# A change to a kernel

A Trainium2 kernel in raw Bass. Each change is traced through the code before it is run; then its result is given, and at the end why.

## The inputs

From the reference program:

~~~python
kernel_name = 'mk_prb_d1_jaxref_r8_047af4'
~~~

The reference program's inputs, by name, type and shape:

~~~text
L0_attn_x: float32 [2, 1024, 128]
L0_attn_qkv_w: float32 [384, 128]
L0_attn_qkv_b: float32 [384]
L0_attn_out_w: float32 [128, 128]
L0_attn_out_b: float32 [128]
L0_ffn_ew: float32 [6, 3]
L0_ffn_act_w: float32 [6]
L0_ffn_We: float32 [20, 128, 128]
L0_ffn_be: float32 [20, 128]
L0_ffn_Wq: float32 [6, 128, 128]
L0_ffn_Wk: float32 [6, 128, 128]
L0_ffn_Wv: float32 [6, 128, 128]
L0_ffn_Wo: float32 [6, 128, 128]
L0_ffn_ln_g: float32 [128]
L0_ffn_ln_b: float32 [128]
~~~

## The kernel

This version passes the check below. Parts that the changes do not touch are left out, as marked.

~~~python
import concourse.bass as bass
from concourse import mybir
# ... lines 3 to 8 stand in the diff
D = 128
NB, S = 2, 1024
T = NB * S
TT = T // 128
TB = S // 128
CH = 512
NCH = S // CH
HA, DA = 16, 8
HB, DB = 8, 16
NODES, PREV = 6, 5
# ... lines 19 to 35 stand in the diff
        n = min(c + 1, PREV)
        out.append(((first + n - 1, first, first + n // 2), (c, c - n + 1, c - n + 1 + n // 2)))
        first += n
    return out
KEY_TILES = {"A": [[0], [1, 7], [2, 6], [3, 5], [4]], "B": [[j] for j in range(TB)]}
N_TILES = {kind: len(KEY_TILES[kind]) for kind in "AB"}
N_PROBS = {"A": 5, "B": 4}
MT_SLOT = {"A": 1, "B": 3}
def key_tiles(kind, i):
    out, at = [], 0
    for j in KEY_TILES[kind][i]:
        q0 = 128 * j if kind == "A" else 0
        out.append((j, at, q0))
        at += S - q0
    return out
def query_tiles(kind, i):
    if kind == "B":
        return [(i, 0, S)]
    return [(TB - 1 - j, at, at + S - q0) for j, at, q0 in key_tiles(kind, i)]
def width(kind, i):
    return query_tiles(kind, i)[-1][2]
def pieces(kind, i):
    return [(lo, min(lo + CH, width(kind, i))) for lo in range(0, width(kind, i), CH)]
def last_tile(kind, g):
    return [j for tiles in KEY_TILES[kind] for j in tiles if kind == "B" or 128 * j < GQ * (g + 1)][-1]
# ... lines 61 to 72 left out
KINDS = ["A0", "AL", "AZ", "B0", "BL", "BE", "T"]
# ... lines 74 to 95 left out
class Count:
    def __init__(self, **per):
        self.per = {k: per.get(k, 0) for k in KINDS}
    def before(self, kind, r):
        n = sum(self.per[x] * TIMES[x] for x in KINDS[:KINDS.index(kind)])
        return n + r * self.per[kind] if TIMES[kind] > 1 and self.per[kind] else n
    def after(self, kind, r):
        return self.before(kind, r) + self.per[kind]
def pieces_before(kind, k):
    return sum(N_PIECES[kind_at(kind, u, 2)] for u in range(k) if kind_at(kind, u, 2))
def steps_before(kind, k, lag):
    return sum(N_TILES[kind_at(kind, u, lag)] for u in range(k) if kind_at(kind, u, lag))
PHASES = Count(A0=1, AL=1, AZ=1, B0=1, BL=1, BE=1)
PIECES = Count(**{k: pieces_before(k, STEPS[k]) for k in KINDS})
MAXIMA = Count(**{k: steps_before(k, UP, 0) for k in KINDS if k != "T"})
ADDED = Count(**{k: steps_before(k, STEPS[k], 2) for k in KINDS})
PREPS = Count(AZ=1, B0=1, BL=1)
PREP_STEPS = Count(**{k: len(EXTRA[k]) for k in ("AZ", "B0", "BL")})
NODE_PHASES = Count(BL=1)
NORMS = Count(B0=NB, BL=1, BE=1, T=1)
# ... lines 116 to 122 stand in the diff
    return ADDED.before(kind, r) + steps_before(kind, k + 3, 2)
def piece_no(kind, k, j):
    which = kind_at(kind, k, 2)
    return pieces_before(kind, k) + sum(len(pieces(which, t)) for t in range(j))
def prep_no(kind, what, w):
    return [v for _, v in sorted(EXTRA[kind].items())].index((what, w)) + 1
def dual_attention_kernel(nc, x, w_qk, w_va, w_oa, b_a, out_b, cos, sin, ew, act_w, we_t, we_q,
                          be, wq, wk, wv, wo, ln_g, ln_b, out):
    ctx = ExitStack()
    with ctx:
        def sb(name, shape, dt=F32):
            return ctx.enter_context(nc.sbuf_tensor(name, shape, dt))
        def pb(name, shape, dt=F32):
# ... lines 136 to 151 stand in the diff
        vtok_b = sb("vtok_b", [128, NB * TB * D])
        comp = sb("comp", [128, NODES * 5 * D])
        cur = sb("cur", [128, 4 * D])
        cur_bias = sb("cur_bias", [128, 3])
        bias_b = sb("bias_b", [128, NODES * 3])
        w_a = sb("w_a", [128, 6 * D])
        bias_a = sb("bias_a", [128, 5])
        ctx_a = sb("ctx_a", [128, T])
        table = sb("table", [128, 2 * S])
# ... lines 161 to 179 stand in the diff
        be_sb = sb("be_sb", [128, NODES * 3])
        vbias = sb("vbias", [128, NODES * 3])
        row_o = sb("row_o", [1, 128])
# ... lines 183 to 189 left out
        zeros = sb("zeros", [128, CH])
        fin = sb("fin", [128, T])
        raw_w = srcT[:, 2 * T:5 * T]
        we_t_sb = raw_w[:, 0:NODES * 3 * D]
        we_q_sb = raw_w[:, NODES * 3 * D:NODES * 4 * D]
        w4_sb = raw_w[:, NODES * 4 * D:NODES * 8 * D]
        xn = fin
        exps = {"B": probs, "A": probs + [rec_b]}
        s1 = [pb(f"s1_{n}", [128, S]) for n in range(2)]
        s2 = [pb(f"s2_{n}", [128, CH]) for n in range(2)]
# ... lines 200 to 212 stand in the diff
         xa_done, fin_ps, fin_sb, fin_stats, fin_pow, out_ready, stored) = [sem(n) for n in sems.split()]
        x_in = [sem(f"x_in{n}") for n in range(NB)]
        qk_in = [sem(f"qk_in{n}") for n in range(RING)]
        mrow_in = [sem(f"mrow_in{n}") for n in range(RING)]
        ctx_out = [sem(f"ctx_out{n}") for n in range(2)]
# ... lines 218 to 223 stand in the diff
                return
            eng.wait_ge(s, value)
        def walk(eng, phase):
            phase("A0", 0, 0, 0)
# ... lines 228 to 231 left out
            with eng.Fori(1, NODES) as c:
# ... lines 233 to 244 left out
        def _(sp):
            xt = x.rearrange("(t p) d -> p t d", p=128)
            def load_x(h):
                sp.dma_start(xtok[:, h * S:(h + 1) * S].rearrange("p (t d) -> p t d", d=D),
                             xt[:, h * TB:(h + 1) * TB, :]).then_inc(x_in[h], 16)
# ... lines 250 to 252 left out
            sp.dma_start(bias_a[:, :], b_a).then_inc(wa_in, 16)
# ... lines 254 to 262 left out
            sp.dma_start(we_q_sb.rearrange("p (n d) -> p n d", n=NODES),
                         we_q.rearrange("n p d -> p n d")).then_inc(wb_in, 16)
            for n, w in enumerate((wq, wk, wv, wo)):
                sp.dma_start(w4_sb[:, n * NODES * D:(n + 1) * NODES * D].rearrange("p (n d) -> p n d", n=NODES),
# ... lines 267 to 293 stand in the diff
                dims, slot = (DA, DB)[which == "B"], k % RING
# ... lines 295 to 305 stand in the diff
            def store(n):
                t0, tiles = FINISH[n]
                sp.wait_ge(out_ready, n + 1)
# ... lines 309 to 312 left out
            def read_before(kind, r, b, which_of, what):
                which, heads, width = ("A", HA, DA) if kind == "B0" else ("B", HB, DB)
                cols = heads * S // 128
                for n in which_of:
# ... lines 317 to 323 left out
                    dst = ctx_a[:, n * S:(n + 1) * S] if which == "A" else ctx_b
# ... lines 325 to 327 left out
            def spread_reciprocals(kind, r, b):
                which, heads, width = ("A", HA, DA) if kind == "B0" else ("B", HB, DB)
# ... lines 330 to 335 left out
                for n, batch in enumerate(norm_batches(kind, b)):
                    dst = table[:, n * S:(n + 1) * S] if which == "A" else rec_b[:, :]
                    src = rec_dram[which][bass.ds(batch, 1), :, :].rearrange("o h n -> (o h) n")
                    sp.dma_start(dst, src.unsqueeze(1).broadcast_to([heads, width, S])).then_inc(rec_in, 16)
            def phase(kind, r, c, b):
                ph = PHASES.before(kind, r)
                for k in range(STEPS[kind]):
# ... lines 343 to 350 left out
                    if k in READ_AT.get(kind, {}):
                        for s in ctx_out if k == 2 else ():
                            sp.wait_ge(s, 16 * (UP // 2) * ph)
                        sp.wait_ge(prep_ps, PREP_STEPS.before(kind, r))
                        if kind == "T":
                            sp.wait_ge(fin_ps, 2)
                        read_before(kind, r, b, READ_AT[kind][k], "sums")
                    if k == SPREAD_AT.get(kind):
# ... lines 359 to 373 stand in the diff
                        sp.dma_start(vsrc[:, :], srcT[:, bass.ds((c + 1) // 2 * T + b * S, S)]
                                     ).then_inc(vsrc_in, 16)
# ... lines 376 to 382 stand in the diff
                        store(0)
            walk(sp, phase)
            for n in range(1, len(FINISH)):
                store(n)
# ... lines 387 to 393 stand in the diff
            pl = nc.gpsimd
            pl.memset(ident[:, :], 0.0).then_inc(pool_const, 1)
            pl.memset(mask_q[:, :], 0.0).then_inc(pool_const, 1)
            pl.memset(mask_k[:, :], 0.0).then_inc(pool_const, 1)
            pool.wait_ge(pool_const, 3)
            pl.affine_select(out=ident[:, :], in_=ident[:, :], pattern=[[-1, 128]], compare_op=ALU.not_equal,
                             fill=1.0, base=0, channel_multiplier=1).then_inc(pool_const, 1)
            pl.memset(power[:, :], -0.5).then_inc(pool_const, 1)
            pool.wait_ge(pool_const, 5)
            pl.tensor_copy(ident_h[:, :], ident[:, :]).then_inc(pool_const, 1)
            for n in range(NB):
                pool.wait_ge(ln_stats, n + 1)
                pl.tensor_tensor(rstd[:, n * TB:(n + 1) * TB], rstd[:, n * TB:(n + 1) * TB],
                                 power[:, n * TB:(n + 1) * TB], ALU.pow).then_inc(ln_pow, 1)
            pl.affine_select(out=mask_q[:, :], in_=mask_q[:, :], pattern=[[-1, 128]], compare_op=ALU.is_ge,
                             fill=MASKED, base=0, channel_multiplier=1).then_inc(pool_const, 1)
            pl.affine_select(out=mask_k[:, :], in_=mask_k[:, :], pattern=[[1, 128]], compare_op=ALU.is_ge,
# ... lines 411 to 442 stand in the diff
                    u = UP * ph + k
                    if kind_at(kind, k, 1):
                        v, nm, mp = u - 1, neg_max[(k - 1) % 2], mparts[(k - 1) % 2]
                        pool.wait_ge(max_done, MAXIMA.before(kind, r) + (steps_before(kind, k, 0) if k else 0))
                        need(pool, mt_ready, v - 1)
                        pl.tensor_tensor(mp[:, 0:TB], nm[:, :], zeros[:, 0:TB], ALU.add).then_inc(max_parts, 1)
                        pool.wait_ge(max_parts, 4 * v + 1)
                        pl.tensor_tensor(mres[:, :], nm[:, :], mp[:, 0:TB], ALU.subtract).then_inc(max_parts, 1)
                        pool.wait_ge(max_parts, 4 * v + 2)
                        pl.tensor_tensor(mp[:, TB:2 * TB], mres[:, :], zeros[:, 0:TB], ALU.add).then_inc(max_parts, 1)
                        pool.wait_ge(max_parts, 4 * v + 3)
                        pl.tensor_tensor(mp[:, 2 * TB:3 * TB], mres[:, :], mp[:, TB:2 * TB],
                                         ALU.subtract).then_inc(max_parts, 1)
                    if kind != "T":
                        which = kind[0]
                        dims = (DA, DB)[which == "B"]
# ... lines 459 to 461 left out
                        if kind in ("A0", "AL") and k == 0:
                            pool.wait_ge(va_sb, TT // 4 if kind == "AL" else TB // 4)
                        if which == "B":
                            pool.wait_ge(v_ready, NCH * PREPS.before(kind, r))
                        src = (vtok_a, vtok_b)[which == "B"][:, :].rearrange("p (t d) -> p t d", d=D)
                        pl.tensor_copy(vs[k % RING][:, :, 0:dims],
                                       src[:, bass.ds(batch * TB, TB), bass.ds(head * dims, dims)]
                                       ).then_inc(vs_ready, 1)
                    if kind == "A0" and k == 0:
                        pool.wait_ge(bias_used, 4)
                        xt3 = xtok[:, :].rearrange("p (t d) -> p t d", d=D)
                        pl.tensor_tensor(xt3, xt3, lnb[:, :].unsqueeze(1).broadcast_to([128, TT, D]), ALU.add
# ... lines 474 to 480 stand in the diff
                        pool.wait_ge(bias_used, 2)
                        pl.tensor_copy(cur[:, 0:2 * D], comp[:, 0:2 * D]).then_inc(cur_ready, 1)
                        pl.tensor_copy(cur_bias[:, 0:2], bias_b[:, 0:2]).then_inc(cur_ready, 1)
                    if kind == "BL" and k == 0:
                        pool.wait_ge(mrow_sb, u - 1)
                        pl.tensor_tensor(cur[:, 0:2 * D], comp[:, bass.ds(c * 5 * D, 2 * D)], zeros[:, 0:2 * D],
                                         ALU.add).then_inc(cur_ready, 1)
                        pl.tensor_copy(cur[:, 2 * D:4 * D], comp[:, bass.ds(c * 5 * D - 2 * D, 2 * D)]
                                       ).then_inc(cur_ready, 1)
                        pl.tensor_copy(cur_bias[:, 0:2], bias_b[:, bass.ds(c * 3, 2)]).then_inc(cur_ready, 1)
                        pl.tensor_copy(cur_bias[:, 2:3], bias_b[:, bass.ds(c * 3 - 1, 1)]).then_inc(cur_ready, 1)
                    if kind == "T" and k == 0:
                        deviations(0)
                    if k == NORM_AT.get(kind):
                        pool.wait_ge(rec_in, 16 * NORMS.after(kind, r))
                        pool.wait_ge(ctx_in, 16 * (S // GQ) * NORMS.after(kind, r))
                        if kind == "B0":
                            for n in range(NB):
                                pl.tensor_tensor(ctx_a[:, n * S:(n + 1) * S], ctx_a[:, n * S:(n + 1) * S],
                                                 table[:, n * S:(n + 1) * S], ALU.mult).then_inc(ctx_ready, 1)
                        else:
# ... lines 502 to 516 stand in the diff
        @block.scalar
        def _(act):
            def transposed(g):
                act.wait_ge(xt_ps, g + 1)
# ... lines 521 to 531 stand in the diff
            def products(n):
                for w in range(3):
                    act.wait_ge(comp_ps, n + 1)
                    nc.scalar.activation(comp[:, (5 * n + w) * D:(5 * n + w + 1) * D],
                                         half[n % 4][:, w * D:(w + 1) * D], ACT.Copy,
                                         scale=ewb[:, 3 * n + w:3 * n + w + 1]).then_inc(comp_sb, 1)
            transposed(0)
            transposed(1)
            for n in range(2 * NCH):
                high_part(n)
# ... lines 542 to 548 stand in the diff
            for g in range(TB // 4):
                values_a(g)
            for n in range(2, NODES):
                products(n)
            def phase(kind, r, c, b):
                ph = PHASES.before(kind, r)
                for k in range(STEPS[kind]):
                    u = UP * ph + k
                    for i in range(TURNS[kind]):
                        if i == MT_SLOT[which_turns(kind)] + 1 and kind_at(kind, k, 1):
# ... lines 559 to 561 left out
                            nc.scalar.copy(mrows[(k - 1) % 2][:, :], misc_rows).then_inc(mrow_sb, 1)
                        which = kind_at(kind, k, 2)
                        j = step_at(kind, which, i)
                        if j is not None:
                            x0 = PIECES.before(kind, r) + piece_no(kind, k, j)
# ... lines 567 to 569 left out
                            for n, (lo, hi) in enumerate(pieces(which, j)):
                                bank = (piece_no(kind, k, j) + n) % 2
                                act.wait_ge(s2_ready, x0 + n + 1)
                                nc.scalar.activation(buf[:, lo:hi], s2[bank][:, 0:hi - lo], ACT.Exp,
                                                     scale=scale).then_inc(exp_done, 1)
                        if i == 0 and kind_at(kind, k, 3):
                            act.wait_ge(pv_done, added(kind, r, k - 3))
                            need(act, ctx_out[(k - 3) % 2], 16 * ((UP // 2) * ph + (k - 3) // 2))
# ... lines 578 to 585 stand in the diff
            def extra(kind, r, c, b, ph, what, w):
                preps = PREPS.before(kind, r)
                steps = PREP_STEPS.before(kind, r) + (prep_no(kind, what, w) if kind in PREPARES else 0)
                if what == "node":
                    act.wait_ge(prep_ps, steps)
                    act.wait_ge(cur_ready, CUR_FIRST + CUR_COPIES.after(kind, r))
                    nc.scalar.activation(srcT[:, bass.ds(c * T + b * S + w * CH, CH)], misc[:, :], ACT.Identity,
                                         bias=cur_bias[:, 2:3]).then_inc(node_ready, 1)
                elif what in ("q", "k"):
# ... lines 595 to 601 stand in the diff
                elif what == "v":
                    act.wait_ge(prep_ps, steps)
                    need(act, vs_ready, UP * ph)
                    nc.scalar.copy(vtok_b[:, bass.ds(b * TB * D + w * CH, CH)], misc[:, :]).then_inc(v_ready, 1)
                elif what == "va":
                    act.wait_ge(va_ps, w + 1)
                    nc.scalar.copy(vtok_a[:, w * CH:(w + 1) * CH], misc[:, :]).then_inc(va_sb, 1)
                elif what == "fin":
                    act.wait_ge(fin_ps, w + 1)
                    nc.scalar.copy(fin[:, w * CH:(w + 1) * CH], misc[:, :]).then_inc(fin_sb, 1)
            walk(act, phase)
            for w in range(NCH):
                act.wait_ge(fin_ps, NCH + w + 1)
                nc.scalar.copy(fin[:, S + w * CH:S + (w + 1) * CH], (misc, s2[0])[w][:, :]).then_inc(fin_sb, 1)
        @block.vector
        def _(dve):
            ve = nc.vector
            order = [0]
            def after(ins):
                order[0] += 1
                ins.then_inc(dve_order, 1)
                dve.wait_ge(dve_order, order[0])
            def moments(src, t0, tiles):
                for t in range(t0, t0 + tiles):
                    last = ve.bn_stats(stats[:, 6 * t:6 * t + 6], src[:, t * D:(t + 1) * D])
                after(last)
                for t in range(t0, t0 + tiles):
# ... lines 629 to 635 stand in the diff
                moments(xtok, n * TB, TB)
                ve.tensor_scalar_add(rstd[:, n * TB:(n + 1) * TB], mv[:, 2 * n * TB + 1:2 * (n + 1) * TB:2], EPS_A
                                     ).then_inc(ln_stats, 1)
            for t in range(TT):
                if t % TB == 0:
                    dve.wait_ge(ln_pow, t // TB + 1)
                ve.tensor_scalar(xn[:, t * D:(t + 1) * D], xtok[:, t * D:(t + 1) * D], mv[:, 2 * t:2 * t + 1],
                                 rstd[:, t:t + 1], ALU.subtract, ALU.mult).then_inc(xn_ready, 1)
            def turn(m, bank):
                n, h = m // 2, m % 2
# ... lines 646 to 667 stand in the diff
                                 actb[:, n:n + 1], None, ALU.mult)
                last = ve.tensor_scalar(comp[:, (5 * n + 4) * D:(5 * n + 5) * D], we_q_sb[:, n * D:(n + 1) * D],
                                        ewb[:, 3 * n:3 * n + 1], None, ALU.mult)
            last.then_inc(wo_ready, 1)
            def biases(w):
                dve.wait_ge(bias_ps, w + 1)
                if w == 0:
                    ve.tensor_tensor(vbias[:, :], misc[:, 0:3 * NODES], ewb[:, :], ALU.mult).then_inc(bias_used, 1)
                    dve.wait_ge(bias_used, 1)
# ... lines 677 to 679 left out
                elif w == 1:
                    ve.tensor_tensor(bias_b[:, 2:3 * NODES:3], misc[:, 0:NODES], bias_b[:, 2:3 * NODES:3],
                                     ALU.add).then_inc(bias_used, 1)
                elif w == 2:
                    ve.tensor_tensor(row_o[:, :], misc[0:1, 0:128], row_o[:, :], ALU.add)
                    ve.tensor_copy(row_n[:, :], misc[0:1, 128:256]).then_inc(bias_used, 1)
# ... lines 686 to 694 left out
            def finish(n):
                t0, tiles = FINISH[n]
                dve.wait_ge(fin_pow, n + 1)
                for t in range(t0, t0 + tiles):
                    last = ve.tensor_scalar(fin[:, t * D:(t + 1) * D], fin[:, t * D:(t + 1) * D], mv[:, 2 * t:2 * t + 1],
# ... lines 700 to 705 left out
            def phase(kind, r, c, b):
                ph = PHASES.before(kind, r)
# ... lines 708 to 710 left out
                for k in range(STEPS[kind]):
                    u = UP * ph + k
                    for i in range(TURNS[kind]):
                        if kind != "T":
# ... lines 715 to 718 left out
                            for t, lo, hi in query_tiles(kind[0], i):
                                last = ve.tensor_reduce(neg_max[k % 2][:, t:t + 1], s1[n % 2][:, lo:hi], AX.X,
# ... lines 721 to 749 left out
        def _(pe):
            te = nc.tensor
            def mm(dst, lhsT, rhs, start=True, stop=True):
                return te.matmul(dst, lhsT, rhs, start=start, stop=stop)
# ... lines 754 to 818 left out
            def context(which, u, i, k, exp_no):
# ... lines 820 to 823 left out
                for j, at, q0 in key_tiles(which, i):
                    for g in range(q0 // GQ, S // GQ):
                        lo, hi = max(g * GQ, q0), (g + 1) * GQ
                        last = te.matmul(cps[g * VW:(g + 1) * VW, lo - g * GQ:GQ], vs[k % RING][:, j, :],
# ... lines 828 to 831 left out
            def release(kind, r, what, w):
                preps = PREPS.before(kind, r)
# ... lines 834 to 852 left out
            def extra(kind, r, c, b, what, w):
# ... lines 854 to 860 left out
                elif what in ("q", "k"):
# ... lines 862 to 865 left out
                    at = (c // PREV if op else c) * T + b * S + w * CH
                    mm(misc[:, :], cur[:, op * D:(op + 1) * D], srcT[:, bass.ds(at, CH)]).then_inc(prep_ps, 1)
                elif what == "v":
                    pe.wait_ge(vsrc_in, 16 * PREPS.after(kind, r))
                    for t in range(4):
                        last = mm(misc[:, t * D:(t + 1) * D], vsrc[:, w * CH + t * 128:w * CH + (t + 1) * 128],
# ... lines 872 to 880 left out
                elif what == "xa":
                    pe.wait_ge(ctx_ready, NB)
                    for t in range(4):
                        last = mm(misc[:, t * D:(t + 1) * D], ctx_a[:, (4 * w + t) * 128:(4 * w + t + 1) * 128],
                                  w_a[:, 5 * D:6 * D])
                    last.then_inc(xa_ps, 1)
                else:
                    pe.wait_ge(ctx_ready, NORMS.after(kind, r))
                    last_node(0, w, misc, ("skip", "context"))
            def last_node(batch, w, bank, terms):
                at = (5 * (NODES - 1)) * D
                for t in range(4 * w, 4 * w + 4):
                    dst, tok = bank[:, t % 4 * D:(t % 4 + 1) * D], slice(t * 128, (t + 1) * 128)
                    src = (NODES - 1) * T + batch * S + t * 128
                    if "skip" in terms:
                        mm(dst, srcT[:, src:src + 128], comp[:, at + 4 * D:at + 5 * D],
                           start="context" in terms or t % 4 == 0, stop=False)
                        mm(dst, ones_row[:, :], row_n[:, :], start=False, stop=False)
                    if "context" in terms:
                        last = mm(dst, ctx_b[:, tok], comp[:, at + 3 * D:at + 4 * D], start=False,
# ... lines 901 to 906 stand in the diff
                    u = UP * ph + k
# ... lines 908 to 950 stand in the diff
                        elif j:
                            context(which, u - 2, j - 1, k - 2, PIECES.before(kind, r) + piece_no(kind, k, j))
                        if i == MT_SLOT[which_turns(kind)] and kind_at(kind, k, 1):
                            pe.wait_ge(max_parts, 4 * u)
                            bank_free(kind, r, k, i, False)
                            te.transpose(misc_rows, mparts[(k - 1) % 2][:, :], ident_h[:, :]).then_inc(mt_ready, 1)
# ... lines 957 to 960 left out
            pe.wait_ge(fin_sb, NCH)
# ... lines 962 to 1008 left out
~~~

## The check

Each version is built for the chip and then run in the instruction-level simulator with its race detector on. The run must end, and the outputs must be finite and agree with the reference within bounds. A version can fail by a data race, a semaphore race, a deadlock, NaN or inf, wrong values, a read of memory that it has not written, or a refusal by the build. The simulator fills memory that was never written with NaN and refuses most reads of bytes that still belong to an earlier tile. The race detector takes semaphore waits and drains, with what follows from them, as order. Queue order serves between TensorE's matmuls and transposes, except in the row-tile case below; on another engine it does not order a compute instruction's write after an earlier compute instruction's read, whatever the distance. It also counts as data races, when nothing orders them, two engines on one PSUM bank and 32-partition quadrant, reads included; two matmuls from different row tiles of one tiling mode into one bank and quadrant; and two Pool instructions in which different Q7 cores both read or both write the same 16 partitions, the cores being counted from each operand's start partition. A wait on an engine's compute instruction covers its earlier compute instructions. Most reads of SBUF or PSUM bytes last written under another tensor's name are refused, padding included.

## Change 1, to the kernel above

~~~diff
--- before.py
+++ after.py
@@ -3,6 +3,7 @@
 from contextlib import ExitStack
 F32 = mybir.dt.float32
 BF16 = mybir.dt.bfloat16
+FR = mybir.dt.float32r
 ACT = mybir.ActivationFunctionType
 ALU = mybir.AluOpType
 AX = mybir.AxisListType
@@ -19,17 +20,19 @@
 UP = 8
 RING = 4
 STAGES = 4
-KROW = 96
-MROW = KROW
-KALL = KROW + 3
+KROW = 48
+HALF = 64
+MROW = HALF + KROW
+KALL = MROW + 3
 GQ = 256
 VW = 32
 LROW = 16
 SCALE_A, SCALE_B = DA ** -0.5, DB ** -0.5
 EPS_A, EPS_B = 1e-5, 1e-6
 MASKED = -1e30
-Q_ROWS = [(0, 3, 1), (3, 6, 2), (4, 5, 1)]
-K_ROWS = [(2, 5, 1), (1, 6, 4), (0, 1, 1)]
+TERMS = 3
+Q_ROWS = [(0, 2, 1), (2, 3, 1)]
+K_ROWS = [(0, 3, 2), (1, 2, 1)]
 def edges():
     first, out = 0, []
     for c in range(NODES):
@@ -116,7 +119,7 @@
 CUR_COPIES = Count(BL=4)
 CUR_FIRST = 2
 FINISH = [(0, TB), (TB, TB // 2), (TB + TB // 2, TB // 2)]
-N_CONST = 10 + 2 * RING
+N_CONST = 17 + 2 * RING
 def added(kind, r, k):
     if k < -3:
         return ADDED.before(kind, r) - (N_TILES[kind_at(kind, 0, 3)] if kind_at(kind, 0, 3) else 0)
@@ -136,16 +139,16 @@
             return ctx.enter_context(nc.psum_tensor(name, shape, dt))
         def sem(name):
             return ctx.enter_context(nc.semaphore(name))
-        qk_dram = {"A": nc.dram_tensor("dram_qk_a", (2, 6, NB * HA * DA, S), BF16).ap(),
-                   "B": nc.dram_tensor("dram_qk_b", (2, 6, NB * HB * DB, S), BF16).ap()}
+        qk_dram = {"A": nc.dram_tensor("dram_qk_a", (2, TERMS, NB * HA * DA, S), F32).ap(),
+                   "B": nc.dram_tensor("dram_qk_b", (2, TERMS, NB * HB * DB, S), F32).ap()}
         raw_dram = {"A": nc.dram_tensor("dram_raw_a", (NB * HA, 128, GQ), F32).ap(),
                     "B": nc.dram_tensor("dram_raw_b", (NB * HB, 128, GQ), F32).ap()}
         rec_dram = {"A": nc.dram_tensor("dram_rec_a", (NB, HA, S), F32).ap(),
                     "B": nc.dram_tensor("dram_rec_b", (NB, HB, S), F32).ap()}
         srcT = sb("srcT", [128, NODES * T])
         xtok = sb("xtok", [128, TT * D])
-        qs = [sb(f"qs{s}", [128, S], BF16) for s in range(RING)]
-        ks = [sb(f"ks{s}", [128, S], BF16) for s in range(RING)]
+        qs = [sb(f"qs{s}", [128, S], FR) for s in range(RING)]
+        ks = [sb(f"ks{s}", [128, S], FR) for s in range(RING)]
         vs = [sb(f"vs{s}", [128, TB, VW]) for s in range(RING)]
         probs = [sb(f"probs{s}", [128, S]) for s in range(N_PROBS["B"])]
         vtok_a = sb("vtok_a", [128, TT * D])
@@ -161,19 +164,22 @@
         ctx_b = sb("ctx_b", [128, S])
         rec_b = sb("rec_b", [128, S])
         vsrc = sb("vsrc", [128, S])
+        rope = [vsrc[:, s * CH:(s + 1) * CH] for s in range(2)]
         full = [sb(f"full{s}", [128, CH]) for s in range(STAGES)]
-        parts = [sb(f"parts{s}", [128, 3, CH], BF16) for s in range(STAGES)]
+        high = [sb(f"high{s}", [128, CH], FR) for s in range(STAGES)]
         csb = [sb(f"csb{s}", [128, GQ]) for s in range(2)]
         neg_max = [sb(f"neg_max{s}", [128, TB]) for s in range(2)]
         mres = sb("mres", [128, TB])
         mparts = [sb(f"mparts{s}", [128, 3 * TB], BF16) for s in range(2)]
-        mrows = [sb(f"mrows{s}", [3 * TB, 128], BF16) for s in range(2)]
+        mrows = [sb(f"mrows{s}", [3 * TB, 128], FR) for s in range(2)]
         sums = sb("sums", [128, 4 * 64])
-        rope = [sb(f"rope{s}", [128, CH]) for s in range(2)]
         ident = sb("ident", [128, 128])
         ident_h = sb("ident_h", [128, 128], BF16)
         mask_q = sb("mask_q", [128, 128], BF16)
         mask_k = sb("mask_k", [128, 128], BF16)
+        swap_h = sb("swap_h", [128, 128], BF16)
+        swap_q = sb("swap_q", [128, 128], BF16)
+        swap_k = sb("swap_k", [128, 128], BF16)
         ones_row = sb("ones_row", [1, 128])
         ewb = sb("ewb", [128, NODES * 3])
         actb = sb("actb", [128, NODES])
@@ -200,13 +206,13 @@
         cps = pb("cps", [128, CH])
         misc = pb("misc", [128, CH])
         sems = ("wqk_in wa_in wb_in dve_const pool_const ln_stats ln_pow xn_ready xt_ps xt_sb dve_order rot_ps rot_done "
-                "rope_full rope_hi rope_res rope_mid a_low va_ps va_sb comp_ps comp_sb wo_ready bias_ps bias_used x_ready "
+                "rope_full rope_hi rope_low va_ps va_sb comp_ps comp_sb wo_ready bias_ps bias_used x_ready "
                 "cur_ready s1_ready max_done max_parts "
                 "mt_ready mrow_sb s2_ready exp_done pv_done ctx_sb vs_ready prep_ps prep_full parts_done v_ready "
                 "node_ready vsrc_in sums_in ctx_in rec_ready rec_out rec_in ctx_ready last_ctx xa_ps xa_done fin_ps fin_sb "
                 "fin_stats fin_pow out_ready stored")
         (wqk_in, wa_in, wb_in, dve_const, pool_const, ln_stats, ln_pow, xn_ready, xt_ps, xt_sb, dve_order, rot_ps, rot_done,
-         rope_full, rope_hi, rope_res, rope_mid, a_low, va_ps, va_sb, comp_ps, comp_sb, wo_ready, bias_ps,
+         rope_full, rope_hi, rope_low, va_ps, va_sb, comp_ps, comp_sb, wo_ready, bias_ps,
          bias_used, x_ready, cur_ready, s1_ready, max_done,
          max_parts, mt_ready, mrow_sb, s2_ready, exp_done, pv_done, ctx_sb, vs_ready, prep_ps, prep_full,
          parts_done, v_ready, node_ready, vsrc_in, sums_in, ctx_in, rec_ready, rec_out, rec_in, ctx_ready, last_ctx, xa_ps,
@@ -218,6 +224,7 @@
         written = sem("written")
         a_written = [sem(f"a_written{n}") for n in range(STAGES)]
         half = [s1[n // 2][:, n % 2 * CH:(n % 2 + 1) * CH] for n in range(4)]
+        low = [f[:, :].bitcast(FR) for f in full]
         misc_rows = misc[0:3 * TB, 0:64].bitcast(BF16)
         def need(eng, s, value):
             if isinstance(value, int) and value <= 0:
@@ -267,27 +274,27 @@
                              w.rearrange("n p d -> p n d")).then_inc(wb_in, 16)
             sp.dma_start(lng[:, :], ln_g.partition_broadcast(128)).then_inc(wb_in, 16)
             sp.dma_start(lnb[:, :], ln_b.partition_broadcast(128)).then_inc(wb_in, 16)
-            def write_parts(which, n, rows, op, w, done, parts_ready, only=(0, 1, 2)):
+            def write_parts(which, n, rows, op, w, done, parts_ready, only=(0, 1)):
                 for part in only:
                     lo, hi, step = (Q_ROWS, K_ROWS)[op][part]
                     groups = len(range(lo, hi, step))
                     sp.wait_ge(*parts_ready[part])
                     sp.dma_start(qk_dram[which][op, lo:hi:step, rows, w * CH:(w + 1) * CH
                                                 ].rearrange("r p s -> p r s"),
-                                 parts[n % STAGES][:, part:part + 1, :].broadcast_to([128, groups, CH])
+                                 (high[n % STAGES][:, :].bitcast(F32), full[n % STAGES][:, :])[part].unsqueeze(1
+                                 ).broadcast_to([128, groups, CH])
                                  ).then_inc(done, 16)
-            def write_a(n, only=(0, 1, 2)):
+            def write_a(n, only=(0, 1)):
                 b, w, op = n // (2 * NCH), n // 2 % NCH, n % 2
                 write_parts("A", n, slice(b * 128, (b + 1) * 128), op, w, a_written[n % STAGES],
-                            [(rope_hi, n + 1), (rope_mid, n + 1), (a_low, n + 1)], only)
+                            [(rope_hi, n + 1), (rope_low, n + 1)], only)
             for n in range(2 * NCH):
                 write_a(n, [0])
                 if n:
-                    write_a(n - 1, [2])
-                write_a(n, [1])
-            write_a(2 * NCH - 1, [2])
+                    write_a(n - 1, [1])
+            write_a(2 * NCH - 1, [1])
             for s in a_written:
-                sp.wait_ge(s, 3 * 16)
+                sp.wait_ge(s, 2 * 16)
             def load_unit(kind, r, k, b):
                 which = "B" if kind[0] == "B" or (kind, k) == ("AZ", UP) else "A"
                 row = 0 if (kind, k) == ("AZ", UP) else head_row(kind, r, k, b)
@@ -295,11 +302,12 @@
                 if k < UP:
                     need(sp, pv_done, added(kind, r, k - RING))
                 else:
-                    need(sp, written, 4 * 3 * 16 * PREPS.after(kind, r))
-                for op, dst in ((0, qs[slot]), (1, ks[slot])):
-                    sp.dma_start(dst[0:6 * dims, :],
-                                 qk_dram[which][op, :, bass.ds(row * dims, dims), :]
-                                 ).then_inc(qk_in[slot], 16)
+                    need(sp, written, 4 * 2 * 16 * PREPS.after(kind, r))
+                for first in (0, HALF):
+                    for op, dst in ((0, qs[slot]), (1, ks[slot])):
+                        sp.dma_start(dst[first:first + TERMS * dims, :].bitcast(F32),
+                                     qk_dram[which][op, :, bass.ds(row * dims, dims), :]
+                                     ).then_inc(qk_in[slot], 16)
             sp.wait_ge(dve_const, 3 * RING)
             sp.wait_ge(pool_const, N_CONST)
             load_unit("A0", 0, 0, 0)
@@ -359,15 +367,15 @@
                         spread_reciprocals(kind, r, b)
                     if kind_at(kind, k, 1):
                         sp.wait_ge(mrow_sb, u)
-                        sp.dma_start(qs[(k - 1) % RING][MROW:KALL, :].rearrange("a (i n) -> a i n", n=128),
-                                     mrows[(k - 1) % 2][:, :]).then_inc(mrow_in[(k - 1) % RING], 16)
+                        sp.dma_start(qs[(k - 1) % RING][MROW:KALL, :].bitcast(F32).rearrange("a (i n) -> a i n", n=128),
+                                     mrows[(k - 1) % 2][:, :].bitcast(F32)).then_inc(mrow_in[(k - 1) % RING], 16)
                     if k in READ_AT.get(kind, {}):
                         read_before(kind, r, b, READ_AT[kind][k], "contexts")
                     if kind == "A0" and 3 <= k < 3 + 2 * NCH:
                         write_a(2 * NCH + k - 3)
                     if kind == "A0" and k == UP - 1:
                         for s in a_written:
-                            sp.wait_ge(s, 2 * 3 * 16)
+                            sp.wait_ge(s, 2 * 2 * 16)
                     if kind in PREPARES and k == 5:
                         need(sp, node_ready, 2 * NODE_PHASES.after(kind, r))
                         need(sp, prep_ps, PREP_STEPS.before(kind, r))
@@ -376,7 +384,7 @@
                     for n in CUT_AT[kind].get(k, []):
                         g = 4 * PREPS.before(kind, r) + n
                         write_parts("B", n, bass.ds(b * 128, 128), n // 2, n % 2, written,
-                                    [(parts_done, 4 * g + 1), (parts_done, 4 * g + 3), (parts_done, 4 * g + 4)])
+                                    [(parts_done, 2 * g + 1), (parts_done, 2 * g + 2)])
                     if k == UP - 1 and kind not in ("BE", "T"):
                         load_unit(kind, r, UP, b)
                     if kind == "T" and k == 1:
@@ -387,7 +395,7 @@
             sp.wait_ge(stored, 16 * len(FINISH))
             for s in ctx_out:
                 sp.wait_ge(s, 16 * UP // 2 * (NB * HA // UP + NODES * NB))
-            sp.wait_ge(written, 4 * 3 * 16 * NODES * NB)
+            sp.wait_ge(written, 4 * 2 * 16 * NODES * NB)
             sp.wait_ge(rec_out, 16 * NORMS.after("T", 0))
         @block.gpsimd
         def _(pool):
@@ -411,32 +419,36 @@
                              fill=MASKED, base=0, channel_multiplier=-1).then_inc(pool_const, 1)
             pl.memset(ones_row[:, :], 1.0).then_inc(pool_const, 1)
             pl.memset(zeros[:, :], 0.0).then_inc(pool_const, 1)
+            for swapped in (swap_h, swap_q, swap_k):
+                pl.memset(swapped[:, :], 0.0).then_inc(pool_const, 1)
+            pool.wait_ge(pool_const, 13)
+            pl.affine_select(out=swap_h[:, :], in_=swap_h[:, :], pattern=[[-1, 128]], compare_op=ALU.not_equal,
+                             fill=1.0, base=HALF, channel_multiplier=1).then_inc(pool_const, 1)
+            pl.affine_select(out=swap_q[:, :], in_=swap_q[:, :], pattern=[[-1, 128]], compare_op=ALU.is_ge,
+                             fill=MASKED, base=HALF, channel_multiplier=1).then_inc(pool_const, 1)
+            pl.affine_select(out=swap_k[:, :], in_=swap_k[:, :], pattern=[[1, 128]], compare_op=ALU.is_ge,
+                             fill=MASKED, base=HALF, channel_multiplier=-1).then_inc(pool_const, 1)
+            pool.wait_ge(pool_const, 14)
+            pl.affine_select(out=swap_h[:, :], in_=swap_h[:, :], pattern=[[-1, 128]], compare_op=ALU.not_equal,
+                             fill=1.0, base=-HALF, channel_multiplier=1).then_inc(pool_const, 1)
             pool.wait_ge(dve_const, 3 * RING)
             for s in range(RING):
                 pl.memset(vs[s][:, :, LROW:LROW + 1], 1.0).then_inc(pool_const, 1)
             for s in range(RING):
                 pool.wait_ge(pool_const, N_CONST - RING + s)
-                pl.memset(ks[s][MROW:128, :], 1.0).then_inc(pool_const, 1)
+                pl.memset(ks[s][MROW - MROW % 32:128, :].bitcast(F32), 1.0).then_inc(pool_const, 1)
             pool.wait_ge(pool_const, N_CONST)
-            def low_part(n):
-                pool.wait_ge(rope_mid, n + 1)
-                pl.tensor_tensor(parts[n % STAGES][:, 2, :], full[n % STAGES][:, :], parts[n % STAGES][:, 1, :],
-                                 ALU.subtract).then_inc(a_low, 1)
             def deviations(n):
                 t0, tiles = FINISH[n]
                 pool.wait_ge(fin_stats, n + 1)
                 pl.tensor_tensor(rstd[:, t0:t0 + tiles], rstd[:, t0:t0 + tiles], power[:, t0:t0 + tiles], ALU.pow
                                  ).then_inc(fin_pow, 1)
-            def rest(n):
+            def low_part(n):
                 pool.wait_ge(rope_hi, n + 1)
-                pl.tensor_tensor(full[n % STAGES][:, :], full[n % STAGES][:, :], parts[n % STAGES][:, 0, :],
-                                 ALU.subtract).then_inc(rope_res, 1)
-            rest(0)
-            for n in range(1, 2 * NCH):
-                if n < 2 * NCH - 1:
-                    rest(n)
-                low_part(n - 1)
-            low_part(2 * NCH - 1)
+                pl.tensor_tensor(low[n % STAGES], full[n % STAGES][:, :], high[n % STAGES][:, :].bitcast(F32),
+                                 ALU.subtract).then_inc(rope_low, 1)
+            for n in range(2 * NCH):
+                low_part(n)
             def phase(kind, r, c, b):
                 ph = PHASES.before(kind, r)
                 for k in range(STEPS[kind]):
@@ -474,7 +486,6 @@
                                          ).then_inc(x_ready, 1)
                     if kind == "A0" and 2 <= k < 2 + 2 * NCH:
                         n = 2 * NCH + k - 2
-                        rest(n)
                         low_part(n)
                     if kind == "A0" and k == UP - 1:
                         pool.wait_ge(comp_sb, 3 * NODES)
@@ -502,15 +513,12 @@
                             pl.tensor_tensor(ctx_b[:, :], ctx_b[:, :], rec_b[:, :], ALU.mult).then_inc(ctx_ready, 1)
                     for n in CUT_AT[kind].get(k, []):
                         g = 4 * PREPS.before(kind, r) + n
-                        f, p = full[n % STAGES], parts[n % STAGES]
+                        f, p = full[n % STAGES], high[n % STAGES]
                         pool.wait_ge(prep_full, g + 1)
-                        pl.tensor_tensor(p[:, 0, :], f[:, :], zeros[:, :], ALU.add).then_inc(parts_done, 1)
-                        pool.wait_ge(parts_done, 4 * g + 1)
-                        pl.tensor_tensor(f[:, :], f[:, :], p[:, 0, :], ALU.subtract).then_inc(parts_done, 1)
-                        pool.wait_ge(parts_done, 4 * g + 2)
-                        pl.tensor_tensor(p[:, 1, :], f[:, :], zeros[:, :], ALU.add).then_inc(parts_done, 1)
-                        pool.wait_ge(parts_done, 4 * g + 3)
-                        pl.tensor_tensor(p[:, 2, :], f[:, :], p[:, 1, :], ALU.subtract).then_inc(parts_done, 1)
+                        pl.tensor_tensor(p[:, :], f[:, :], zeros[:, :], ALU.add).then_inc(parts_done, 1)
+                        pool.wait_ge(parts_done, 2 * g + 1)
+                        pl.tensor_tensor(low[n % STAGES], f[:, :], p[:, :].bitcast(F32), ALU.subtract
+                                         ).then_inc(parts_done, 1)
             walk(pool, phase)
             for n in range(1, len(FINISH)):
                 deviations(n)
@@ -521,11 +529,8 @@
                 nc.scalar.copy(srcT[:, g * CH:(g + 1) * CH], half[g]).then_inc(xt_sb, 1)
             def high_part(n):
                 act.wait_ge(rope_full, n + 1)
-                need(act, a_written[n % STAGES], 3 * 16 * (n // STAGES))
-                nc.scalar.copy(parts[n % STAGES][:, 0, :], full[n % STAGES][:, :]).then_inc(rope_hi, 1)
-            def middle_part(n):
-                act.wait_ge(rope_res, n + 1)
-                nc.scalar.copy(parts[n % STAGES][:, 1, :], full[n % STAGES][:, :]).then_inc(rope_mid, 1)
+                need(act, a_written[n % STAGES], 2 * 16 * (n // STAGES))
+                nc.scalar.copy(high[n % STAGES][:, :], full[n % STAGES][:, :]).then_inc(rope_hi, 1)
             def values_a(g):
                 act.wait_ge(va_ps, g + 1)
                 nc.scalar.copy(vtok_a[:, g * CH:(g + 1) * CH], half[2 + g]).then_inc(va_sb, 1)
@@ -542,7 +547,6 @@
                 if n == 0:
                     transposed(2)
                     transposed(3)
-                middle_part(n)
             act.wait_ge(wb_in, 16 * 11)
             products(0)
             products(1)
@@ -578,8 +582,6 @@
                             nc.scalar.copy(csb[(k - 3) % 2][:, :], cps[:, 0:GQ]).then_inc(ctx_sb, 1)
                         if kind == "A0" and 2 <= k < 2 + 2 * NCH and i == 1:
                             high_part(2 * NCH + k - 2)
-                        if kind == "A0" and 2 <= k < 2 + 2 * NCH and i == 3:
-                            middle_part(2 * NCH + k - 2)
                         done = (k, i - 1) if i else (k - 1, TURNS[kind] - 1)
                         if done in EXTRA[kind]:
                             extra(kind, r, c, b, ph, *EXTRA[kind][done])
@@ -595,7 +597,7 @@
                     n = 2 * (what == "k") + w
                     act.wait_ge(prep_ps, steps)
                     act.wait_ge(cur_ready, CUR_FIRST + CUR_COPIES.after(kind, r))
-                    need(act, written, 4 * 3 * 16 * preps)
+                    need(act, written, 4 * 2 * 16 * preps)
                     bias = cur_bias[:, (what == "k"):(what == "k") + 1]
                     nc.scalar.activation(full[n % STAGES][:, :], misc[:, :], ACT.Identity, bias=bias
                                          ).then_inc(prep_full, 1)
@@ -629,7 +631,7 @@
                     last = ve.bn_aggr(mv[:, 2 * t:2 * t + 2], stats[:, 6 * t:6 * t + 6])
                 after(last)
             for s in range(RING):
-                for ring in (qs[s][:, :], ks[s][:, :], vs[s][:, :, :]):
+                for ring in (qs[s][:, :].bitcast(F32), ks[s][:, :].bitcast(F32), vs[s][:, :, :]):
                     ve.memset(ring, 0.0).then_inc(dve_const, 1)
             for n in range(NB):
                 dve.wait_ge(x_in[n], 16)
@@ -646,22 +648,18 @@
                 w, op = n // 2 % NCH, n % 2
                 dve.wait_ge(rot_ps, m + 1)
                 need(dve, rope_full, n)
-                ve.scalar_tensor_tensor(rope[h][:, :], bank[:, :], bias_a[:, 2 * op + h:2 * op + h + 1],
+                ve.scalar_tensor_tensor(rope[h], bank[:, :], bias_a[:, 2 * op + h:2 * op + h + 1],
                                         table[:, h * S + w * CH:h * S + (w + 1) * CH], ALU.add, ALU.mult
                                         ).then_inc(rot_done, 1)
                 if h:
                     dve.wait_ge(rot_done, m + 1)
-                    need(dve, a_low, n - STAGES + 1)
-                    ve.tensor_tensor(full[n % STAGES][:, :], rope[0][:, :], rope[1][:, :], ALU.add
+                    need(dve, a_written[n % STAGES], 2 * 16 * (n // STAGES))
+                    ve.tensor_tensor(full[n % STAGES][:, :], rope[0], rope[1], ALU.add
                                      ).then_inc(rope_full, 1)
             dve.wait_ge(wa_in, 16 * 6)
             for n in range(2 * NCH):
                 for h in range(2):
                     turn(2 * n + h, (s2[0], s2[1], cps, misc)[(2 * n + h) % 4])
-            n = 2 * NCH - 1
-            dve.wait_ge(rope_hi, n + 1)
-            ve.tensor_tensor(full[n % STAGES][:, :], full[n % STAGES][:, :], parts[n % STAGES][:, 0, :],
-                             ALU.subtract).then_inc(rope_res, 1)
             dve.wait_ge(wb_in, 16 * 11)
             for n in range(NODES):
                 ve.tensor_scalar(comp[:, (5 * n + 3) * D:(5 * n + 4) * D], w4_sb[:, (3 * NODES + n) * D:(3 * NODES + n + 1) * D],
@@ -901,6 +899,33 @@
                                   stop="skip" in terms or t % 4 == 3)
                 if "context" in terms:
                     last.then_inc(fin_ps, 1)
+            def query_pieces(kind, i):
+                cut = [(t, at, end, max(lo, at), min(hi, end))
+                       for t, at, end in query_tiles(kind[0], i) for lo, hi in pieces(kind[0], i)]
+                return [x for x in cut if x[3] < x[4]]
+            def scores_by_query(kind, k, bank, t, at, end, lo, hi):
+                q, ky = qs[k % RING], ks[k % RING]
+                diagonal = kind[0] == "A" and hi == end
+                last = mm(bank[:, lo:hi], q[0:KROW, t * 128:(t + 1) * 128], ky[0:KROW, lo - at:hi - at],
+                          stop=not diagonal)
+                if diagonal:
+                    mm(bank[:, end - 128:end], ident_h[0:HALF, :], mask_q[0:HALF, :], start=False, stop=False)
+                    last = mm(bank[:, end - 128:end], swap_h[0:HALF, :], swap_q[0:HALF, :], start=False)
+                return last
+            def scores_by_key(which, k, j, bank, lo, hi):
+                q, ky = qs[k % RING], ks[k % RING]
+                for t, at, q0 in key_tiles(which, j):
+                    first, end = max(lo, at), min(hi, at + S - q0)
+                    if first >= end:
+                        continue
+                    diagonal = which == "A" and first == at
+                    last = mm(bank[:, first - lo:end - lo], ky[HALF:KALL, t * 128:(t + 1) * 128],
+                              q[HALF:KALL, q0 + first - at:q0 + end - at], stop=not diagonal)
+                    if diagonal:
+                        to = bank[:, at - lo:at - lo + 128]
+                        mm(to, ident_h[HALF:128, :], mask_k[HALF:128, :], start=False, stop=False)
+                        last = mm(to, swap_h[HALF:128, :], swap_k[HALF:128, :], start=False)
+                return last
             def phase(kind, r, c, b):
                 ph = PHASES.before(kind, r)
                 for k in range(STEPS[kind]):
@@ -908,43 +933,24 @@
                     which = kind_at(kind, k, 2)
                     for i in range(TURNS[kind]):
                         j = step_at(kind, which, i)
-                        if j is not None:
-                            q, ky = qs[(k - 2) % RING], ks[(k - 2) % RING]
-                            if i == 0:
-                                pe.wait_ge(mrow_in[(k - 2) % RING], 16 * (2 * ph + (k - 2) // RING + 1))
-                            for n, (lo, hi) in enumerate(pieces(which, j)):
+                        by_key = pieces(which, j) if j is not None else []
+                        by_query = query_pieces(kind, i) if kind != "T" else []
+                        for n in range(max(len(by_key), len(by_query))):
+                            if n < len(by_query):
+                                if (i, n) == (0, 0):
+                                    pe.wait_ge(qk_in[k % RING], 64 * (2 * ph + k // RING + 1))
+                                tile = steps_before(kind, k, 0) + i
+                                if n == 0:
+                                    need(pe, max_done, MAXIMA.before(kind, r) + tile - 1)
+                                last = scores_by_query(kind, k, s1[tile % 2], *by_query[n])
+                                if n == len(by_query) - 1:
+                                    last.then_inc(s1_ready, 1)
+                            if n < len(by_key):
+                                if (j, n) == (0, 0):
+                                    pe.wait_ge(mrow_in[(k - 2) % RING], 16 * (2 * ph + (k - 2) // RING + 1))
                                 x0 = piece_no(kind, k, j) + n
-                                bank = s2[x0 % 2]
                                 need(pe, exp_done, PIECES.before(kind, r) + x0 - 1)
-                                for t, at, q0 in key_tiles(which, j):
-                                    first, end = max(lo, at), min(hi, at + S - q0)
-                                    if first >= end:
-                                        continue
-                                    diagonal = which == "A" and first == at
-                                    last = mm(bank[:, first - lo:end - lo], ky[0:KALL, t * 128:(t + 1) * 128],
-                                              q[0:KALL, q0 + first - at:q0 + end - at], stop=not diagonal)
-                                    if diagonal:
-                                        last = mm(bank[:, at - lo:at - lo + 128], ident_h[:, :], mask_k[:, :],
-                                                  start=False)
-                                last.then_inc(s2_ready, 1)
-                        if kind != "T":
-                            q, ky = qs[k % RING], ks[k % RING]
-                            if i == 0:
-                                pe.wait_ge(qk_in[k % RING], 32 * (2 * ph + k // RING + 1))
-                            n = steps_before(kind, k, 0) + i
-                            need(pe, max_done, MAXIMA.before(kind, r) + n - 1)
-                            for t, at, end in query_tiles(kind[0], i):
-                                for lo, hi in pieces(kind[0], i):
-                                    lo, hi = max(lo, at), min(hi, end)
-                                    if lo >= hi:
-                                        continue
-                                    diagonal = kind[0] == "A" and hi == end
-                                    last = mm(s1[n % 2][:, lo:hi], q[0:KROW, t * 128:(t + 1) * 128],
-                                              ky[0:KROW, lo - at:hi - at], stop=not diagonal)
-                                    if diagonal:
-                                        last = mm(s1[n % 2][:, end - 128:end], ident_h[:, :], mask_q[:, :],
-                                                  start=False)
-                            last.then_inc(s1_ready, 1)
+                                scores_by_key(which, k - 2, j, s2[x0 % 2], *by_key[n]).then_inc(s2_ready, 1)
                         if i == 0 and kind_at(kind, k, 3):
                             context(kind_at(kind, k, 3), u - 3, N_TILES[kind_at(kind, k, 3)] - 1, k - 3,
                                     PIECES.before(kind, r) + pieces_before(kind, k))
~~~

### Trace

1. Hunks in order.
- Constants: `KROW = 48`, `HALF = 64`, so MROW = 112 and KALL = 115; three row terms; two-entry Q_ROWS/K_ROWS.
- `N_CONST = 17 + 2 * RING` = 25.
- qk DRAM becomes F32 with 3 terms; qs/ks/mrows become FR; `parts` becomes `high`; `rope` moves into `vsrc`; `swap_h/q/k` are new.
- Semaphores: rope_res, rope_mid and a_low go; rope_low comes.
- `low` is a bitcast of `full`.
- SP: two-part writes, four-DMA loads, mrow target rows 112..114, and new counts for a_written, written and parts_done.
- Pool: seven constant instructions, the ks ones, low_part, and a two-step cut.
- ACT: high_part, no middle_part, new `written` count.
- DVE: bitcast memsets, rope slices, a_written wait.
- PE: query scores on rows 0..47 and key scores on rows 64..114, interleaved; split masks; qk_in 64.

2. Do the row terms pair? For Q, part 0 goes to rows 0,1 and part 1 to row 2: hi, hi, lo. For K, `(0, 3, 2)` gives rows 0,2 and `(1, 2, 1)` row 1: hi, lo, hi. The products are hi·hi, hi·lo and lo·hi; only lo·lo is missing. The group counts 2 and 1 equal the broadcasts. The width of an fp32r mantissa is not stated by the Trainium skill, but the split keeps the remainder in either case.

3. Which operand rows hold what? For A, dims = 8: loads fill 0..23 and 64..87. Query scores read 0..47, where 24..47 are zero from the DVE memset. Key scores read 64..114. In qs, 88..111 are zero and 112..114 are mrows. In ks, 88..95 are zero, and `ks[s][MROW - MROW % 32:128, :]` makes 96..127 ones. Do the ones at 96..111 spoil A? They meet zero q rows. For B, dims = 16: loads fill 0..47 and 64..111, replacing those ones, while 112..114 stay ones. A units never follow B units in `KINDS`. This closes: every read row is written and contributes the right value.

4. Masks. `swap_h` gets 1 where p - j + 64 = 0, then where p - j - 64 = 0, so row p points to column (p+64) mod 128.
- Query: ident rows 0..63 add mask_q[m] for m < 64. Swap rows 0..63 add swap_q[m-64] for m >= 64, masked where n > m. Correct.
- Key: ident rows 64..127 add mask_k[m] for m >= 64. Swap rows send k to m = k-64, and swap_k masks where j < k-64 = m. Correct.

Each mask pair comes after the main matmul with `start=False`, inside one 512-column bank. A later `start=True` in that bank clears bits, not data, as the Trainium skill's PSUM page says, so finished columns survive. For A turn 1 the cuts are 0..512, 512..896 and 896..1024, and each is complete before the next.

5. Could row tiles share a bank? Query contractions of 48 and 64 rows start at 0, and all write s1. Key contractions of 51 and 64 rows start at 64, and all write s2. The two 64-row tiles never write one bank. Interleaving happens at whole-piece granularity, so no group is cut by another in its own bank.

6. Pool constants: the old ten, three memsets to 13, three selects to 16, the last select 17, four vs and four ks to 25. `wait_ge(pool_const, 14)` covers the first swap_h select before the second reads it; Pool is FIFO and swap_q/swap_k touch other tensors. The first ks memset waits for 21, so all vs memsets are done; each next one waits for the one before, and then 25. That orders the operands starting at partition 96 against those starting at 0. PE meets the masks only after qk_in, whose loads follow SP's wait for N_CONST.

7. Stage buffers in A. For n = 0..3 there is no old user. For n = 4, DVE waits for a_written[0] >= 32: both DMAs of n = 0. Part 1 waited for rope_low, so Pool's read of high and write of full are covered too. ACT's high_part uses the same 32. SP waits for 32 before issuing a second round and for 64 at A0 k = 7, so no partial count is mistaken for completion. Pool's `low_part` waits rope_hi, after ACT's read of full; its in-place subtraction runs at equal addresses.

8. Stage buffers in B. ACT waits for written >= 128·preps, which is 4·2·16. Pool writes high (2g+1), waits, and writes low into full (2g+2); SP waits for exactly those. For AZ, preps = 0: is full still being read by A's last DMA? SP waited for 64 before loading later units. PE's AZ work follows qk_in of those units, and ACT's prep_ps wait follows PE. Ordered.

9. `rope` in `vsrc`: can the vsrc DMA race with rope? For n = 7, SP waited for rope_hi, ACT had waited for rope_full, and that increment is on the add which reads rope. The DMA issues later, in a preparing phase. Between turns, `need(dve, rope_full, n)` orders the overwrite. The name is vsrc throughout.

10. PE waits. A unit's load is four DMAs on one slot semaphore: 64, matching `64 * (2 * ph + k // RING + 1)`. The query piece now goes before the key piece. Query waits on max_done (tile-1), which DVE meets from s1_ready already issued; key waits on exp_done (x0-1), which ACT meets from earlier s2_ready. No cycle appears between them in the printed lines. The mrow wait moved from i == 0 to (j, n) == (0, 0), which is still ahead of tile 0's first key read. `step_at` is left out.

11. Slot reuse at k = UP has no pv_done wait. SP at k = 7 waited for mrow_sb u, which follows PE's transpose in step 7. Unit 4's key scores were in step 6. The new rows 64..111 fall under the same order. The mrow DMA's rows 112..114 are disjoint from loads.

12. Space per partition. srcT 49152, xtok 8192, qs+ks 32768, vs 4096, probs 16384, vtok 16384, comp 15360, cur 2048, w_a 3072, ctx_a+table 16384, ctx_b+rec_b+vsrc 12288, full+high 16384, csb 2048, mrows 1024, sums 1024, identities, masks and swaps 2048, ones_row+row_o 1024, zeros 2048, fin 8192: 209920. The seven left-out lines match row_n, lng, lnb, stats, mv, rstd and power, about 2176 by use: 212096. Small tensors add 536 bytes, or about 704 rounded to 32: about 212800. The SBUF page's approximate 208 KiB is 212992, so it fits by under 200 bytes. The builder's exact rounding is not printed; the printed numbers do not exceed the limit.

13. Legality. HWDGE cannot cast, and the Trainium skill's DMA page says a float32r destination always casts. Every load, mrow move and store bitcasts to F32, so no cast remains. The producers of high, low and mrows write as FR. The bf16 mask matmuls join fp32r groups, each with matching operand types. mrows hold exact bf16 parts.

14. No fault follows. The riskiest access is the reuse of `full`, now read by DMA; it closes with `need(dve, a_written[n % STAGES], 2 * 16 * (n // STAGES))` and the `written` wait. The residual risk is the tight SBUF sum and builder rules for fp32r operands loaded as F32. The forecast is a pass.

Verdict before the run: it passes the check (chance of passing: 77 in 100).

### Result

The version passed the check. It also gave the right result on a Trainium2 chip.

## Why change 1 passed

A near version failed with a semaphore race:

~~~text
SemaphoreRace: DVE (I-5149) increments semaphore 115:rope_low from 3 to 4 and is not ordered after SP (I-77)'s wait for it >= 1, which can be met by Pool (I-1221) (incremented it to 1) and also by this update: on hardware the wait may pass after either.
~~~

From that version to this one:

~~~diff
--- before.py
+++ after.py
@@ -448,5 +448,5 @@
                 pl.tensor_tensor(low[n % STAGES], full[n % STAGES][:, :], high[n % STAGES][:, :].bitcast(F32),
                                  ALU.subtract).then_inc(rope_low, 1)
-            for n in range(2 * NCH - 1):
+            for n in range(2 * NCH):
                 low_part(n)
             def phase(kind, r, c, b):
@@ -661,8 +661,4 @@
                 for h in range(2):
                     turn(2 * n + h, (s2[0], s2[1], cps, misc)[(2 * n + h) % 4])
-            n = 2 * NCH - 1
-            dve.wait_ge(rope_hi, n + 1)
-            ve.tensor_tensor(low[n % STAGES], full[n % STAGES][:, :], high[n % STAGES][:, :].bitcast(F32),
-                             ALU.subtract).then_inc(rope_low, 1)
             dve.wait_ge(wb_in, 16 * 11)
             for n in range(NODES):
~~~

The point closest to failing is who increments `rope_low`. SP waits for it at `n + 1` before each part-1 DMA, so an increment that a wait does not count must be ordered after that wait or after the increments it counts. In this version every increment comes from Pool: `for n in range(2 * NCH): low_part(n)` gives 1 to 4, and the A0 phase adds the rest with `low_part(n)`.

The near version looped only to `2 * NCH - 1`, so Pool gave 1 to 3 and DVE gave the step from 3 to 4. The message names that DVE increment and SP's wait for at least 1. DVE waited for `rope_hi` at 4, an ACT increment; ACT does not wait there for SP's first `rope_low` wait, so nothing puts that wait first, and nothing puts Pool's increment to 1 before DVE's either. The rule comes from the message: a wait that can be met by one engine's increment and also by another engine's unordered one is a race.

The kernel before the change also split `rope_res` between Pool and DVE. There the waiter was ACT: `middle_part(2)` waited for 3 before `high_part(3)` raised the `rope_hi` that DVE awaited. The change makes SP the waiter, so that protection is gone, and moves the last piece to Pool.

The trace in hindsight. Steps 7 and 8 follow the counts on the shared stage buffers, and they hold, but no step asks which engines increment `rope_low`, the point the near version breaks. Step 13 is false in "Every load, mrow move and store bitcasts to F32": the part-1 store reads `full[n % STAGES][:, :]`, already F32, with no bitcast; its finding of no cast stands. Step 12's total of about 212800 recounts, with under 200 bytes left, but its 2176 rests on left-out lines. Step 9's turns for n = 4 to 7 and step 10's `step_at` lie in left-out lines too. The pass settles the doubts over space and over fp32r operands loaded as F32 for the build, and the chip gave the right result.

To carry over. When a change gives a semaphore a new waiting engine, list every engine that increments it: if two do, check that the second engine's increment is ordered after each earlier wait of the new waiter or after the increments which that wait counts, or leave all increments on one engine's compute instructions.
